# A change to a kernel

A Trainium2 kernel in raw Bass. Each change is traced through the code before it is run; then its result is given, and at the end why.

## The inputs

From the reference program:

~~~python
kernel_name = 'mk_macaron_d2_jaxref_r8_1c7373'
~~~

The reference program's inputs, by name, type and shape:

~~~text
L0_attn_x: float32 [8, 256, 128]
L0_attn_Wq: float32 [128, 128]
L0_attn_bq: float32 [128]
L0_attn_Wk: float32 [128, 128]
L0_attn_bk: float32 [128]
L0_attn_Wv: float32 [128, 128]
L0_attn_bv: float32 [128]
L0_attn_Wo: float32 [128, 128]
L0_attn_bo: float32 [128]
L0_attn_gamma: float32 [128]
L0_attn_beta: float32 [128]
L0_ffn_gate_w: float32 [8, 128]
L0_ffn_w1: float32 [8, 128, 448]
L0_ffn_w3: float32 [8, 128, 448]
L0_ffn_w2: float32 [8, 448, 128]
L1_attn_Wq: float32 [128, 128]
L1_attn_bq: float32 [128]
L1_attn_Wk: float32 [128, 128]
L1_attn_bk: float32 [128]
L1_attn_Wv: float32 [128, 128]
L1_attn_bv: float32 [128]
L1_attn_Wo: float32 [128, 128]
L1_attn_bo: float32 [128]
L1_ffn_W_r: float32 [128, 128]
L1_ffn_W_k: float32 [128, 128]
L1_ffn_W_v: float32 [128, 128]
L1_ffn_mu_r: float32 [128]
L1_ffn_mu_k: float32 [128]
~~~

## The kernel

This version passes the check below. Parts that the changes do not touch are left out, as marked.

~~~python
from contextlib import ExitStack
import numpy as np
import concourse.bass as bass
# ... lines 4 to 9 stand in the diff
ACT = mybir.ActivationFunctionType
AX_X = mybir.AxisListType.X
P = 128
B, S, D = 8, 256, 128
TILES = B * S // P
TPB = S // P
H = 16
HD = D // H
QH = P // 2
HG = 4
HR = H // HG
MW = HD * HR
E = 8
TOPK = 2
PAD = TILES // 2
PAIRS = TOPK * TILES
SLOT_TILES = (PAIRS * P + E * (P - 1)) // P
I = 448
NCH = 4
IC = I // NCH
DECAY = 0.95
EPS = 1e-5
SCALE = float(HD) ** -0.5
C_IDENT, C_MASK, C_BLOCK, C_QDECAY, C_HEAD, C_KDECAY, C_RANK = 0, 128, 256, 384, 512, 528, 529
# ... lines 34 to 39 left out
C_COLS = C_SPARE + SLOT_TILES
# ... lines 41 to 45 left out
def shape_constants():
    c = np.zeros((P, C_COLS), np.float32)
    p = np.arange(P)
    c[:, C_IDENT:C_IDENT + P] = np.eye(P)
    gap = p[None, :] - p[:, None]
# ... lines 51 to 57 stand in the diff
    c[:, C_LANE:C_LANE + P] = p[None, :]
    c[:, C_TILE_ROWS:C_TILE_ROWS + TILES] = P * np.arange(TILES)[None, :]
    c[:, C_LOWER:C_LOWER + E * E] = (np.arange(E)[None, :] < np.arange(E)[:, None]).reshape(1, E * E)
    c[:, C_PAIR:C_PAIR + 2 * PAIRS:2] = 1 + np.arange(PAIRS)[None, :]
    c[:, C_PAIR + 1:C_PAIR + 2 * PAIRS:2] = p[:, None]
    c[:, C_SPARE:C_SPARE + SLOT_TILES] = P + P * (PAIRS + np.arange(SLOT_TILES)[None, :]) + p[:, None]
    return c
# ... lines 65 to 70 stand in the diff
        def sb(name, shape, dt=F32):
            return ctx.enter_context(nc.sbuf_tensor(name, shape, dt))
        def sems(stage, names):
            return {n: ctx.enter_context(nc.semaphore(f"{stage}_{n}")) for n in names.split()}
        X = sb("X", [P, TILES, D])
        consts = sb("consts", [P, C_COLS])
        vecs = sb("vecs", [P, len(V_NAMES)])
        omu = sb("omu", [P, 2])
        rows = sb("rows", [P, len(R_NAMES), D])
        ones = sb("ones", [1, P])
        W = sb("W", [P, len(W_NAMES) + len(WT_NAMES), D])
        gateT = sb("gateT", [P, E])
        W1 = sb("W1", [P, E, I])
        W3 = sb("W3", [P, E, I])
        W2 = sb("W2", [IC, E, NCH, D])
        minus_i = sb("minus_i", [P, P], BF16)
        block_avg = sb("block_avg", [P, P])
        bn = sb("bn", [P, TILES, 6])
        mean = sb("mean", [P, TILES])
# ... lines 90 to 98 stand in the diff
        St = sb("St", [P, 2, D])
        qD = sb("qD", [P, 2, P])
        att = sb("att", [P, 4, HR, HG, P])
        amax = sb("amax", [P, 2, QH], BF16)
# ... lines 103 to 106 left out
        bk_decay = sb("bk_decay", [P, D])
        oT = sb("oT", [P, 2, S])
# ... lines 109 to 119 left out
        need = sb("need", [P, E])
# ... lines 121 to 134 left out
        source_now = sb("source_now", [P, 2, 1], U32)
        target_now = sb("target_now", [P, 2, 1], U32)
# ... lines 137 to 158 stand in the diff
        lane = consts[:, C_LANE:C_LANE + P]
        tile_rows = consts[:, C_TILE_ROWS:C_TILE_ROWS + TILES]
        lower = consts[:, C_LOWER:C_LOWER + E * E].rearrange("p (a b) -> p a b", a=E)
        spare_row = consts[:, C_SPARE:C_SPARE + SLOT_TILES]
        def vec(name):
            n = V_NAMES.index(name)
            return vecs[:, n:n + 1]
        def row(name):
# ... lines 167 to 173 stand in the diff
        norm_names = "xn xnT xT x_done stats "
        MO = {n: sems(n, norm_names + "lg lgT") for n in ("moe1", "moe2")}
        me = sems("moe", "rt exp both count seated claim lanes slots expert source target "
                  "source_now target_now xg_ps xs gu sg h hT_ps hT y ys")
        kept_done, gathered, scattered = ([ctx.enter_context(nc.semaphore(f"{n}{par}")) for par in range(2)]
                                          for n in ("kept_done", "gathered", "scattered"))
# ... lines 180 to 186 stand in the diff
            def turn(i):
                front(i * 2 + 2, 0)
# ... lines 189 to 204 left out
        def after(eng, sem, value):
            if not isinstance(value, int) or value > 0:
                eng.wait_ge(sem, value)
        def two_before(eng, sem, b, each=1):
            after(eng, sem, (b - 1) * each)
        def norm_vector(dve, turn, before):
            dve.wait_ge(*before)
            nc.vector.tensor_tensor(nrm[:, 3, :], bn[:, :, 1], bn[:, :, 4], ALU.add).then_inc(nm["mean"], 1)
            nc.vector.tensor_tensor(nrm[:, 4, :], bn[:, :, 1], bn[:, :, 4], ALU.subtract).then_inc(nm["mean"], 1)
# ... lines 214 to 218 left out
            nc.vector.tensor_scalar(nrm[:, 5, :], nrm[:, 5, :], 1.0 / D, EPS, ALU.mult, ALU.add).then_inc(nm["mean"], 1)
# ... lines 220 to 235 left out
        def front_vector(dve, s, b, par, m=None):
# ... lines 237 to 239 left out
            for j in range(TPB):
                t = b * TPB + j
                nc.vector.tensor_scalar(xn[:, par, j, :], X[:, t, :], mean[:, ds(t, 1)], nrm[:, 2, ds(t, 1)],
                                        ALU.subtract, ALU.mult).then_inc(s["xn"], 1)
        def front_tensor(pe, s, b, par, bank=0):
# ... lines 245 to 248 left out
        def front_scalar(act, s, b, par, bank=0):
            act.wait_ge(s["xnT"], b + 1)
            nc.scalar.copy(xT[:, par, 1:S + 1], ps[:, bank, 0:S]).then_inc(s["xT"], 1)
# ... lines 252 to 264 left out
        def moe_front_vector(dve, s, m, turn, before):
# ... lines 266 to 271 left out
            dve.wait_ge(s["lgT"], B)
# ... lines 273 to 327 left out
            v.tensor_tensor(claim[:, :, :, :], pair_parts[:, :, :].unsqueeze(3).broadcast_to(parts_of),
                            in_tile[:, :, :].unsqueeze(2).broadcast_to(parts_of), ALU.mult).then_inc(me["claim"], 1)
            for n in range(0, PAIRS, LANE_PIECE):
                v.tensor_tensor(lane_of[:, n:n + LANE_PIECE, :],
                                seat16[:, 1, n:n + LANE_PIECE].unsqueeze(2).broadcast_to([P, LANE_PIECE, P]),
                                lane16[:, :].unsqueeze(1).broadcast_to([P, LANE_PIECE, P]), ALU.is_equal).then_inc(me["lanes"], 1)
# ... lines 334 to 367 left out
        def dispatch_tensor(pe, s, m):
            pe.wait_ge(me["both"], m + 1)
            pe.wait_ge(s["xT"], B)
# ... lines 371 to 373 left out
            pe.wait_ge(s["lgT"], B)
            pe.wait_ge(me["claim"], m + 1)
            for n in range(PAIRS):
                if n % LANE_PIECE == 0:
                    pe.wait_ge(me["lanes"], (m * PAIRS + n) // LANE_PIECE + 1)
                last = nc.tensor.matmul(ps[:, 2, 0:2 * SLOT_TILES], lane_of[:, n, :],
                                        claim[:, n].rearrange("p k n -> p (k n)"), start=(n == 0), stop=(n == PAIRS - 1))
            last.then_inc(me["slots"], 1)
# ... lines 382 to 386 left out
        def slot_tiles(eng, step, drain, peel=1, spare=0):
# ... lines 388 to 405 left out
        def moe_pool(pool, s, m, kept, back):
            for par in range(2):
                pool.wait_ge(kept_done[par], (m + 1) * 16 * B // 2)
# ... lines 409 to 432 left out
        def moe_tensor(pe, m):
# ... lines 434 to 448 left out
            def turn_hidden(n, par):
                pe.wait_ge(me["h"], m * SLOT_TILES + n + 1)
                after(pe, me["hT"], m * SLOT_TILES + n - 1)
                for c in range(NCH):
                    last = nc.tensor.transpose(ps[0:IC, 4 + par, c * P:(c + 1) * P],
                                               hb[:, par, c * IC:(c + 1) * IC], ident)
                last.then_inc(me["hT_ps"], 1)
            def down(n, par):
                e = expert_of(n)
                pe.wait_ge(me["hT"], m * SLOT_TILES + n + 1)
                after(pe, me["ys"], m * SLOT_TILES + n)
                for c in range(NCH):
                    last = nc.tensor.matmul(ps[:, 6, 0:D], hT[:, par, c, :], W2[:, e, c, :],
                                            start=(c == 0), stop=(c == NCH - 1))
                last.then_inc(me["y"], 1)
# ... lines 464 to 479 left out
        def moe_scalar(act, m):
            def silu(n, par):
                act.wait_ge(me["gu"], m * SLOT_TILES + n + 1)
                after(act, me["h"], m * SLOT_TILES + n - 1)
                nc.scalar.activation(sg[:, par, :], ps[:, 2 * par, 0:I], ACT.Silu).then_inc(me["sg"], 1)
            def evict_hidden(n, par):
                act.wait_ge(me["hT_ps"], m * SLOT_TILES + n + 1)
                after(act, me["y"], m * SLOT_TILES + n - 1)
                nc.scalar.copy(hT[:, par].rearrange("p c t -> p (c t)"), ps[0:IC, 4 + par, :]).then_inc(me["hT"], 1)
            def evict_output(n, par):
                act.wait_ge(me["y"], m * SLOT_TILES + n + 1)
                after_moved(act, scattered, n - 2, par, m)
                nc.scalar.mul(ys[:, par, :], ps[:, 6, 0:D], 0.5).then_inc(me["ys"], 1)
# ... lines 493 to 504 left out
        def moe_vector(dve, s, m):
# ... lines 506 to 508 left out
            def hidden(n, par):
                dve.wait_ge(me["sg"], m * SLOT_TILES + n + 1)
                after(dve, me["hT_ps"], m * SLOT_TILES + n - 1)
                nc.vector.tensor_tensor(hb[:, par, :], sg[:, par, :], ps[:, 2 * par + 1, 0:I], ALU.mult).then_inc(me["h"], 1)
# ... lines 513 to 533 left out
            slot_tiles(dve, step, drain, peel=2, spare=AHEAD)
            for n in range(0, TILES, KEEP):
                dve.wait_ge(fetched[n // KEEP], 16 * TOPK * (m + 1))
                for k in range(TOPK):
                    for t in range(n, n + KEEP):
                        if k:
                            dve.wait_ge(s["x_done"], n * TOPK + t - n + 1)
# ... lines 541 to 544 left out
        def fetch_outputs(sp, s, m, back):
# ... lines 546 to 548 left out
            for n in range(0, TILES, KEEP):
                for k in range(TOPK):
                    sp.dma_start(yback[:, k, n:n + KEEP, :], by_token[:, k, n:n + KEEP, :]).then_inc(fetched[n // KEEP], 16)
        def rwkv_vector(dve, s, turn, before, stats):
            norm_vector(dve, turn, before)
            def heavy(b, par):
# ... lines 555 to 560 left out
                for k, mu in ((0, "L1_ffn_mu_r"), (1, "L1_ffn_mu_k")):
                    nc.vector.scalar_tensor_tensor(mixed[:, par, k, :], xT[:, par, 1:S + 1], vec(mu),
                                                   mixed[:, par, 2 + k, :], ALU.mult, ALU.add).then_inc(s["mix"], 1)
            def tail(b, par):
                dve.wait_ge(s["v"], b + 1)
                dve.wait_ge(s["rgate"], b + 1)
                nc.vector.scalar_tensor_tensor(rv[:, par, :], ps[:, 6 + par, 0:S], 0.5, rgate[:, par, :],
                                               ALU.mult, ALU.mult).then_inc(s["rv"], 1)
                dve.wait_ge(s["rv"], b + 1)
                update_batch(dve, s, b, rv[:, par, :], stats)
            batches(dve, lambda b, par: front_vector(dve, s, b, par), heavy, tail)
        def rwkv_scalar(act, s, turn):
# ... lines 573 to 576 left out
            def heavy(b, par):
                act.wait_ge(s["rk"], b + 1)
                two_before(act, s["rv"], b)
                nc.scalar.activation(rgate[:, par, :], ps[:, 2 + par, 0:S], ACT.Sigmoid).then_inc(s["rgate"], 1)
                two_before(act, s["v"], b)
                nc.scalar.activation(kact[:, par, 0, :], ps[:, 4 + par, 0:S], ACT.Relu).then_inc(s["krelu"], 1)
                act.wait_ge(s["krelu"], b + 1)
                nc.scalar.activation(kact[:, par, 1, :], kact[:, par, 0, :], ACT.Square).then_inc(s["kact"], 1)
            batches(act, front, heavy, nothing)
        def rwkv_tensor(pe, s, before):
# ... lines 587 to 595 left out
            def tail(b, par):
                pe.wait_ge(s["kact"], b + 1)
                for j in range(TPB):
                    last = nc.tensor.matmul(ps[:, 6 + par, j * P:(j + 1) * P], kact[:, par, 1, j * P:(j + 1) * P],
                                            w("L1_ffn_W_v"), start=True, stop=True)
                last.then_inc(s["v"], 1)
            batches(pe, lambda b, par: front_tensor(pe, s, b, par), heavy, tail)
        UNITS = {"L0_attn_": TPB, "L1_attn_": TPB * TPB}
        NBUF = 4
        def overlapped(eng, prologue, body, epilogue):
            prologue()
            for b in range(3):
                body(b, b % 2, False)
            with eng.Fori(1, B // 2 - 1) as i:
                body(i * 2 + 1, 1, False)
                body(i * 2 + 2, 0, False)
            body(B - 1, 1, True)
            epilogue()
        def has(b, back):
            return not isinstance(b, int) or b >= back
        def attn_tokens_tensor(pe, s, l, b, par):
            after(pe, s["vm"], b * TPB)
            if l == L0:
                after(pe, s["vfull"], b)
                after(pe, s["kd"], b)
# ... lines 621 to 628 stand in the diff
        def attn_v_tensor(pe, s, l, b, par):
            pe.wait_ge(s["xT"], b + 1)
            for j in range(TPB):
                last = nc.tensor.matmul(ps[:, 2, j * P:(j + 1) * P], xT[:, par, 1 + j * P:1 + (j + 1) * P], w(l + "Wv"),
                                        start=True, stop=True)
            if l == L0:
                last = nc.tensor.matmul(ps[:, 2, 2 * P:3 * P], xT[:, par, 1:1 + P], w(l + "Wk"), start=True, stop=True)
            last.then_inc(s["v_ps"], 1)
        def attn_tokens_scalar(act, s, b, par):
            two_before(act, s["v_ps"], b)
# ... lines 639 to 661 stand in the diff
            bias = row(l + "bv")
            for j in range(TPB):
                dst = Vm[:, par, j].rearrange("p (g r) (q d) -> p g (r q) d", r=HR, q=HR)[:, :, 0:HR * HR:HR + 1, :]
                src = ps[:, 2, j * P:(j + 1) * P].rearrange("p (g r d) -> p g r d", g=HG, r=HR)
                nc.vector.tensor_tensor(dst, src, bias.rearrange("p (g r d) -> p g r d", g=HG, r=HR),
                                        ALU.add).then_inc(s["vm"], 1)
            if l == L0:
                nc.vector.tensor_tensor(Vfull[:, par, :], ps[:, 2, 0:P], bias, ALU.add).then_inc(s["vfull"], 1)
                nc.vector.scalar_tensor_tensor(Kd[:, par, :], ps[:, 2, 2 * P:3 * P], k_decay, bk_decay[:, :],
                                               ALU.mult, ALU.add).then_inc(s["kd"], 1)
        def weigh_values(pe, s, par, keys, queries, buf, first, ready):
            for r in range(HR):
                pe.wait_ge(ready[r][0], ready[r][1])
                for g in range(HG):
                    last = nc.tensor.matmul(ps[g * MW:(g + 1) * MW, 7, queries * P:(queries + 1) * P],
                                            Vm[:, par, keys, g * HR + r, :], att[:, buf, r, g, :],
                                            start=(first and r == 0), stop=(r == HR - 1),
                                            skip_group_check=True)
            last.then_inc(s["av"], 1)
        L0 = "L0_attn_"
        def attn0_tensor(pe, s, before):
# ... lines 683 to 688 left out
            def values(b, par, u):
                n = b * TPB + u
                pe.wait_ge(s["vm"], b * TPB + TPB)
                pe.wait_ge(s["st"], b + 1)
                if u == 1:
                    pe.wait_ge(s["qd"], b + 1)
                    nc.tensor.matmul(ps[:, 7, P:2 * P], St[:, par, :], qD[:, par, :], start=True, stop=False,
                                     skip_group_check=True)
                weigh_values(pe, s, par, u, u, 2 * par + u, u == 0, [(s["at"], n * HR + r + 1) for r in range(HR)])
            def output(b, par):
                pe.wait_ge(s["oT"], b + 1)
                after(pe, s["x_done"], b)
                nc.tensor.matmul(ps[:, 0, 0:S], w(L0 + "Wo"), oT[:, par, :], start=True, stop=True).then_inc(s["yps"], 1)
# ... lines 702 to 711 left out
            def prologue():
                pe.wait_ge(*before)
# ... lines 714 to 726 stand in the diff
                scores(0, 1)
                if not last:
                    attn_tokens_tensor(pe, s, L0, b + 1, 1 - par)
                if has(b, 2):
                    turn_output(b - 2)
                scores(0, 2)
                state(b, par)
                scores(0, 3)
                if has(b, 1):
                    output(b - 1, 1 - par)
                if not last:
                    attn_qk_tensor(pe, s, L0, b + 1, 1 - par)
                scores(1, 0)
                if not last:
                    attn_v_tensor(pe, s, L0, b + 1, 1 - par)
# ... lines 742 to 750 stand in the diff
                values(B - 1, 1, 1)
                turn_output(B - 2)
                output(B - 1, 1)
                head_mean(B - 1)
                head_variance(B - 1)
                turn_output(B - 1)
            overlapped(pe, prologue, body, epilogue)
        def attn0_scalar(act, s, turn):
            norm_scalar(act, turn)
            def root(b):
                act.wait_ge(s["gv"], b + 1)
                nc.scalar.activation(gst[:, 6:7], gst[:, 5:6], ACT.Sqrt).then_inc(s["groot"], 1)
# ... lines 763 to 785 stand in the diff
            col = [gst[:, n:n + 1] for n in range(10)]
            def weights(b, par, u, r):
                n = b * TPB + u
                dve.wait_ge(s["sc"], n * HR + r + 1)
                after(dve, s["av"], n - NBUF + 1)
                v.tensor_tensor(att[:, 2 * par + u, r], ps[:, 3 + r, :].rearrange("p (g q) -> p g q", g=HG),
                                decay_mask.unsqueeze(1).broadcast_to([P, HG, P]), ALU.mult).then_inc(s["at"], 1)
            def channel_stats(b):
                dve.wait_ge(s["yps"], b + 1)
# ... lines 795 to 798 left out
                v.scalar_tensor_tensor(col[2], col[0], 0.5, vec(L0 + "bo"), ALU.mult, ALU.add).then_inc(s["ym"], 1)
                v.tensor_tensor(col[1], gbn[:, 1:2], gbn[:, 4:5], ALU.subtract).then_inc(s["ymv"], 1)
# ... lines 801 to 805 left out
            def deviation(b):
                dve.wait_ge(s["gm_ps"], b + 1)
                v.tensor_tensor(col[3], col[2], ps[:, 0, S:S + 1], ALU.subtract).then_inc(s["gm"], 1)
# ... lines 809 to 811 left out
            def scale_output(b):
# ... lines 813 to 818 left out
                v.tensor_tensor(col[8], col[7], vec(L0 + "gamma"), ALU.mult).then_inc(s["ab"], 1)
                dve.wait_ge(s["ab"], b * 3 + 2)
                v.scalar_tensor_tensor(col[2], col[8], col[9], vec(L0 + "beta"), ALU.mult, ALU.add).then_inc(s["ab"], 1)
                dve.wait_ge(s["ab"], b * 3 + 3)
                v.tensor_scalar(yT[:, :], ps[:, 0, 0:S], col[8], col[2], ALU.mult, ALU.add).then_inc(s["yn"], 1)
            def update(b):
                dve.wait_ge(s["ynT"], b + 1)
# ... lines 826 to 839 stand in the diff
                weights(b, par, 0, 2)
                dve.wait_ge(s["st_ps"], b + 1)
                v.tensor_tensor(St[:, par, :], ps[:, 7, S:S + P], block_diag, ALU.mult).then_inc(s["st"], 1)
                weights(b, par, 0, 3)
# ... lines 844 to 849 stand in the diff
                weights(b, par, 1, 2)
                if has(b, 1):
                    deviation(b - 1)
                weights(b, par, 1, 3)
                if has(b, 1):
                    scale_output(b - 1)
            def epilogue():
                update(B - 2)
# ... lines 858 to 862 left out
        L1 = "L1_attn_"
        NU = UNITS[L1]
        DVE_PARTS = 1
        POOL_PARTS = HR - DVE_PARTS
        def attn1_tensor(pe, s, before):
            def values(b, par, u):
                n = b * NU + u
                if u == 0:
                    after(pe, s["oT"], b)
                    pe.wait_ge(s["vm"], b * TPB + TPB)
# ... lines 873 to 875 left out
            def output(b, par):
                pe.wait_ge(s["oT"], b + 1)
                after(pe, s["x_done"], b)
                for j in range(TPB):
                    nc.tensor.matmul(ps[:, 0, j * P:(j + 1) * P], oT[:, par, j * P:(j + 1) * P], w(L1 + "Wo"),
                                     start=True, stop=False)
                    last = nc.tensor.matmul(ps[:, 0, j * P:(j + 1) * P], ones[:, :], row(L1 + "bo")[0:1, :],
                                            start=False, stop=True)
                last.then_inc(s["yps"], 1)
            def prologue():
                pe.wait_ge(*before)
# ... lines 887 to 902 stand in the diff
                    nc.tensor.matmul(ps[:, 3 + 2 * half + k, :], minus_i[:, :],
                                     amax[:, half, :].unsqueeze(1).broadcast_to([P, 2 * HG, QH]),
                                     start=False, stop=True, skip_group_check=True).then_inc(s["sub"], 1)
            def body(b, par, last):
                for u in range(NU):
                    n = b * NU + u
                    scores(b, par, u, 0)
                    if has(b, 1) or u:
                        subtract(n - 1, 1)
                    if u == 0 and not last:
                        attn_tokens_tensor(pe, s, L1, b + 1, 1 - par)
                    if u == 1 and not last:
# ... lines 915 to 921 stand in the diff
                    elif has(b, 1):
                        values(b - 1, 1 - par, u + 2)
                    if u == 0 and not last:
                        attn_qk_tensor(pe, s, L1, b + 1, 1 - par)
            def epilogue():
                subtract(B * NU - 1, 1)
                values(B - 1, 1, 2)
                values(B - 1, 1, 3)
                output(B - 1, 1)
            overlapped(pe, prologue, body, epilogue)
        def attn1_scalar(act, s, turn):
            norm_scalar(act, turn)
# ... lines 934 to 939 stand in the diff
                    act.wait_ge(s["sc"], n * HR + 2 * half + k + 1)
                    nc.scalar.copy(sc16[:, half, k, :], ps[:, 3 + 2 * half + k, :]).then_inc(s["sc16"], 1)
            def exponentials(n, u, half):
                after(act, s["av"], n - NBUF + 1)
                for k in range(2):
                    act.wait_ge(s["sub"], n * HR + 2 * half + k + 1)
                    nc.scalar.activation(att[:, u, 2 * k:2 * k + 2, :, half * QH:(half + 1) * QH].rearrange("p r g q -> p (r g) q"),
                                         ps[:, 3 + 2 * half + k, :].rearrange("p (h q) -> p h q", q=QH), ACT.Exp,
                                         scale=SCALE).then_inc(s["ex"], 1)
            def body(b, par, last):
                for u in range(NU):
                    n = b * NU + u
                    round_scores(n, 0)
                    if has(b, 1) or u:
                        exponentials(n - 1, (u - 1) % NBUF, 1)
                    if u == 0 and not last:
# ... lines 956 to 962 stand in the diff
            def epilogue():
                exponentials(B * NU - 1, NBUF - 1, 1)
                attn_out_scalar(act, s, L1, B - 1, 1)
            overlapped(act, prologue, body, epilogue)
        def attn1_pool(pool, s):
            def normalise(b, u):
                pool.wait_ge(s["rden"], b * NU + u + 1)
                for r in range(DVE_PARTS, HR):
                    nc.gpsimd.tensor_tensor(att[:, u, r], att[:, u, r], rden[:, u % 2, :].unsqueeze(1).broadcast_to([P, HG, P]),
# ... lines 972 to 984 stand in the diff
            def largest(n, half):
                m = n * 2 + half
                dve.wait_ge(s["sc16"], m * 2 + 2)
                v.tensor_tensor(hmax[:, half, 0:512], sc16[:, half, 0, :], sc16[:, half, 1, :], ALU.max).then_inc(s["hmax"], 1)
                for k, width in ((1, 256), (2, 128)):
                    dve.wait_ge(s["hmax"], m * 3 + k)
                    v.tensor_tensor(hmax[:, half, 0:width], hmax[:, half, 0:width], hmax[:, half, width:2 * width],
# ... lines 992 to 994 left out
                v.tensor_tensor(amax[:, half, :], hmax[:, half, 0:QH], hmax[:, half, QH:2 * QH], ALU.max).then_inc(s["mx"], 1)
            def sum_heads(n, u, half):
                dve.wait_ge(s["ex"], n * HR + 2 * half + 2)
# ... lines 998 to 1004 left out
            def normalise(n, u):
                dve.wait_ge(s["rden"], n + 1)
                for r in range(DVE_PARTS):
                    v.tensor_tensor(att[:, u, r], att[:, u, r], rden[:, u % 2, :].unsqueeze(1).broadcast_to([P, HG, P]),
                                    ALU.mult).then_inc(s["at"], 1)
            def update(b):
                dve.wait_ge(s["yps"], b + 1)
# ... lines 1012 to 1017 stand in the diff
                    front_vector(dve, s, b + 1, 1 - par)
                for u in range(NU):
                    n = b * NU + u
                    largest(n, 0)
                    if has(b, 1) or u >= 1:
                        sum_heads(n - 1, (u - 1) % NU, 0)
                    if has(b, 1) or u >= 2:
                        normalise(n - 2, (u - 2) % NU)
                    if u == 2 and not last:
                        values_vector(dve, s, L1, b + 1, 1 - par)
                    largest(n, 1)
# ... lines 1029 to 1034 stand in the diff
                n = B * NU - 1
                sum_heads(n, NU - 1, 0)
                normalise(n - 1, NU - 2)
                sum_heads(n, NU - 1, 1)
                invert(n, NU - 1)
                normalise(n, NU - 1)
                update(B - 1)
            overlapped(dve, prologue, body, epilogue)
        moe1, moe2, rwkv1, rwkv2 = MO["moe1"], MO["moe2"], RW["rwkv1"], RW["rwkv2"]
        attn0, attn1 = AT["attn0"], AT["attn1"]
        kept = [nc.dram_tensor(f"kept{n}", (TILES * P, D), F32, kind="Internal").ap() for n in range(2)]
        back = [nc.dram_tensor(f"back{n}", ((PAIRS + SLOT_TILES) * P, D), F32, kind="Internal").ap() for n in range(2)]
        block = ctx.enter_context(nc.Block())
        @block.sync
        def _(sp):
            for n in range(4):
                sp.dma_start(X[:, n * 4:(n + 1) * 4, :],
                             io["x"][n * 4 * P:(n + 1) * 4 * P, :].rearrange("(t p) d -> p t d", p=P)).then_inc(ld["x"], 16)
            sp.dma_start(gateT[:, :], io["gateT"]).then_inc(ld["small"], 16)
            sp.dma_start(rows[:, :, :], io["rows"].broadcast_to([P, len(R_NAMES), D])).then_inc(ld["small"], 16)
            for n, moe in enumerate((moe1, moe2)):
                keep_tokens(sp, moe, kept[n])
                if n == 0:
                    sp.dma_start(W1[:, :, :], io["w1"]).then_inc(ld["moe"], 16)
                    sp.dma_start(W3[:, :, :], io["w3"]).then_inc(ld["moe"], 16)
                    sp.dma_start(W2[:, :, :, :], io["w2"]).then_inc(ld["moe"], 16)
                    sp.dma_start(W[:, :, :], io["weights"]).then_inc(ld["w"], 16)
# ... lines 1062 to 1066 left out
            sp.wait_ge(final["stored"], 16 * B)
        @block.gpsimd
        def _(pool):
            nc.gpsimd.memset(ones[:, :], 1.0)
            nc.gpsimd.memset(all_ones[:, :], 1.0)
            nc.gpsimd.memset(run[:, :, 0:PAD, :], 0.0)
# ... lines 1073 to 1079 stand in the diff
        def _(dve):
            dve.wait_ge(ld["const"], 32)
            dve.wait_ge(su["zeros"], 1)
            nc.vector.tensor_scalar(omu[:, :], vecs[:, len(V_NAMES) - 2:], -1.0, 1.0, ALU.mult, ALU.add)
            nc.vector.tensor_copy(lane16[:, :], lane)
            nc.vector.tensor_copy(pair_parts[:, :, :], consts[:, C_PAIR:C_PAIR + 2 * PAIRS].rearrange("p (n k) -> p n k", k=2))
            nc.vector.tensor_scalar(minus_i[:, :], ident, -1.0, None, ALU.mult)
            nc.vector.tensor_scalar(block_avg[:, :], block_diag, 1.0 / HD, None, ALU.mult)
            dve.wait_ge(ld["small"], 32)
            nc.vector.tensor_scalar(bk_decay[:, :], row(L0 + "bk"), k_decay, None, ALU.mult).then_inc(su["consts"], 1)
            dve.wait_ge(su["consts"], 1)
            for t in range(TILES):
                dve.wait_ge(ld["x"], 16 * 4)
# ... lines 1093 to 1095 left out
            attn0_vector(dve, attn0, 1, (moe1["stats"], TILES))
            moe_front_vector(dve, moe2, 1, 2, (attn0["stats"], TILES))
            moe_vector(dve, moe2, 1)
            rwkv_vector(dve, rwkv1, 3, (moe2["stats"], TILES), True)
            attn1_vector(dve, attn1, 4, (rwkv1["stats"], TILES))
            rwkv_vector(dve, rwkv2, 5, (attn1["stats"], TILES), False)
        @block.scalar
# ... lines 1103 to 1108 stand in the diff
            attn0_scalar(act, attn0, 1)
            moe_front_scalar(act, moe2, 1, 2)
            moe_scalar(act, 1)
# ... lines 1112 to 1114 left out
        @block.tensor
        def _(pe):
            pe.wait_ge(ld["const"], 32)
            pe.wait_ge(ld["small"], 32)
            pe.wait_ge(su["consts"], 1)
            moe_front_tensor(pe, moe1, (su["stats"], TILES))
            dispatch_tensor(pe, moe1, 0)
# ... lines 1122 to 1127 stand in the diff
            moe_tensor(pe, 1)
            rwkv_tensor(pe, rwkv1, (moe2["stats"], TILES))
            attn1_tensor(pe, attn1, (rwkv1["stats"], TILES))
            rwkv_tensor(pe, rwkv2, (attn1["stats"], TILES))
def kernel(**inputs):
    import concourse.bacc as bacc
    from concourse.bass_utils import run_bass_kernel_spmd as run
    a = {n: np.asarray(v) for n, v in inputs.items()}
# ... lines 1136 to 1141 stand in the diff
        "gateT": a["L0_ffn_gate_w"].T,
        "w1": a["L0_ffn_w1"].transpose(1, 0, 2),
        "w3": a["L0_ffn_w3"].transpose(1, 0, 2),
        "w2": a["L0_ffn_w2"].reshape(E, NCH, IC, D).transpose(2, 0, 1, 3),
    }
    arrays = {n: np.ascontiguousarray(v) for n, v in arrays.items()}
    nc = bacc.Bacc("TRN2", target_bir_lowering=False, num_devices=1)
    io = {n: nc.dram_tensor(f"in_{n}", v.shape, mybir.dt.from_np(v.dtype), kind="ExternalInput").ap()
# ... lines 1150 to 1154 left out
~~~

## The check

Each version is built for the chip and then run in the instruction-level simulator with its race detector on. The run must end, and the outputs must be finite and agree with the reference within bounds. A version can fail by a data race, a semaphore race, a deadlock, NaN or inf, wrong values, a read of memory that it has not written, or a refusal by the build. The simulator fills memory that was never written with NaN and refuses most reads of bytes that still belong to an earlier tile.

## Change 1, to the kernel above

~~~diff
--- before.py
+++ after.py
@@ -4,6 +4,7 @@
 from concourse import mybir
 F32 = mybir.dt.float32
 BF16 = mybir.dt.bfloat16
+F16 = mybir.dt.float16
 I32 = mybir.dt.int32
 U32 = mybir.dt.uint32
 ALU = mybir.AluOpType
@@ -51,7 +52,7 @@
     c[:, C_MASK:C_MASK + P] = np.where(gap >= 0, DECAY ** np.maximum(gap, 0), 0.0)
     c[:, C_BLOCK:C_BLOCK + P] = p[:, None] // HD == p[None, :] // HD
     c[:, C_QDECAY:C_QDECAY + P] = DECAY ** (p[None, :] + 1.0)
-    c[:, C_HEAD:C_HEAD + H] = p[:, None] // HD == np.arange(H)[None, :]
+    c[:, C_HEAD:C_HEAD + HR] = p[:, None] % MW // HD == np.arange(HR)[None, :]
     c[:, C_KDECAY] = DECAY ** (P - 1.0 - p)
     c[:, C_RANK:C_RANK + E] = E - np.arange(E)[None, :]
     c[:, C_BEFORE:C_BEFORE + P] = p[:, None] < p[None, :]
@@ -65,6 +66,15 @@
 LANE_PIECE = 8
 KEEP = 4
 ROUNDER = 1.5 * 2.0 ** 23
+def copying_matrices():
+    c = np.zeros((P, 2, HG, 2, P), np.float16)
+    j = np.arange(MW)
+    for which, blocks in enumerate((((0, 1), (2, 3)), ((0, 2), (1, 3)))):
+        for g in range(HG):
+            for part in range(2):
+                for block in blocks[part]:
+                    c[g * MW + j, which, g, part, block * MW + j] = 1.0
+    return c
 ds = bass.ds
 def build(nc, io, out):
     with ExitStack() as ctx:
@@ -90,9 +100,11 @@
         nrm = sb("nrm", [P, 6, TILES])
         xn = sb("xn", [P, 2, TPB, D])
         xT = sb("xT", [P, 2, S + 1])
-        qT = sb("qT", [P, 2, S])
-        kT = sb("kT", [P, 2, S])
-        Qm = sb("Qm", [P, 2, HR, HG, S])
+        qk = sb("qk", [P, 2, 2, S])
+        qk_part = sb("qk_part", [P, 2, 2, 2, S], F16)
+        copying = sb("copying", [P, 2, HG, 2, P], F16)
+        K4 = sb("K4", [P, 2, HG, S], F16)
+        Q4 = sb("Q4", [P, 2, HR, HG, S], F16)
         Vm = sb("Vm", [P, 2, TPB, H, MW])
         Vfull = sb("Vfull", [P, 2, D])
         Kd = sb("Kd", [P, 2, D])
@@ -137,22 +149,22 @@
         pool_turn = sb("pool_turn", [1, 2])
         xg = sb("xg", [P, 2, D])
         xs = sb("xs", [P, 2, P])
-        sg = sb("sg", [P, 2, I])
-        hb = sb("hb", [P, 2, I])
-        hT = sb("hT", [IC, 2, NCH, P])
         ys = sb("ys", [P, 2, D])
-        yback = Qm.rearrange("p n r g s -> p (n r g s)")[:, 0:PAIRS * D].rearrange("p (k t d) -> p k t d", k=TOPK, d=D)
-        spare = Qm.rearrange("p n r g s -> p (n r g s)")[:, PAIRS * D:]
-        mixed = spare[:, 0:8 * S].rearrange("p (n k s) -> p n k s", n=2, s=S)
-        rgate = spare[:, 8 * S:10 * S].rearrange("p (n s) -> p n s", n=2)
-        kact = spare[:, 10 * S:14 * S].rearrange("p (n k s) -> p n k s", n=2, s=S)
-        rv = spare[:, 14 * S:16 * S].rearrange("p (n s) -> p n s", n=2)
+        roomy = att.rearrange("p n r g q -> p (n r g q)")
+        sg = roomy[:, PAIRS * D:PAIRS * D + 2 * I].rearrange("p (n i) -> p n i", n=2)
+        hb = roomy[:, PAIRS * D + 2 * I:PAIRS * D + 4 * I].rearrange("p (n i) -> p n i", n=2)
+        hT = roomy[0:IC, PAIRS * D + 4 * I:PAIRS * D + 4 * I + 2 * NCH * P].rearrange("p (n c t) -> p n c t", n=2, c=NCH)
+        yback = roomy[:, 0:PAIRS * D].rearrange("p (k t d) -> p k t d", k=TOPK, d=D)
+        mixed = roomy[:, 0:8 * S].rearrange("p (n k s) -> p n k s", n=2, s=S)
+        rgate = roomy[:, 8 * S:10 * S].rearrange("p (n s) -> p n s", n=2)
+        kact = roomy[:, 10 * S:14 * S].rearrange("p (n k s) -> p n k s", n=2, s=S)
+        rv = roomy[:, 14 * S:16 * S].rearrange("p (n s) -> p n s", n=2)
         ps = ctx.enter_context(nc.psum_tensor("ps", [P, 8, 512], F32))
         ident = consts[:, C_IDENT:C_IDENT + P]
         decay_mask = consts[:, C_MASK:C_MASK + P]
         block_diag = consts[:, C_BLOCK:C_BLOCK + P]
         q_decay = consts[:, C_QDECAY:C_QDECAY + P]
-        head_of = consts[:, C_HEAD:C_HEAD + H]
+        head_of = consts[:, C_HEAD:C_HEAD + HR]
         k_decay = consts[:, C_KDECAY:C_KDECAY + 1]
         rank = consts[:, C_RANK:C_RANK + E]
         before_me = consts[:, C_BEFORE:C_BEFORE + P]
@@ -167,7 +179,7 @@
             return rows[:, R_NAMES.index(name), :]
         def w(name):
             return W[:, (W_NAMES + WT_NAMES).index(name), :]
-        ld = sems("load", "const x small w moe")
+        ld = sems("load", "const x small w moe copying")
         su = sems("setup", "zeros consts stats")
         final = sems("final", "stored")
         nm = sems("norm", "mean var root newton ready")
@@ -180,7 +192,7 @@
         turned = [ctx.enter_context(nc.semaphore(f"turned{k}")) for k in range(2)]
         fetched = [ctx.enter_context(nc.semaphore(f"fetched{n}")) for n in range(TILES // KEEP)]
         RW = {n: sems(n, norm_names + "shift mix rk rgate krelu kact v rv") for n in ("rwkv1", "rwkv2")}
-        attn_names = norm_names + "qk_ps v_ps q k qm vm sc at av oT yps "
+        attn_names = norm_names + "qk_ps v_ps q lo copied qm k4 vm sc at av oT yps "
         AT = {"attn0": sems("attn0", attn_names + "vfull kd qd st_ps st ymv ym yvar gm_ps gm dev gv_ps gv groot grs ab yn ynT"),
               "attn1": sems("attn1", attn_names + "sc16 hmax mx sub ex den rden at_pool")}
         def batches(eng, front, heavy, tail):
@@ -621,8 +633,7 @@
             front_tensor(pe, s, b, par, 2)
         def attn_qk_tensor(pe, s, l, b, par):
             pe.wait_ge(s["xT"], b + 1)
-            after(pe, s["q"], b)
-            after(pe, s["k"], b)
+            after(pe, s["k4"], b * 2)
             x = xT[:, par, 1:S + 1]
             nc.tensor.matmul(ps[:, 1, 0:S], w(l + "Wq"), x, start=True, stop=True)
             nc.tensor.matmul(ps[:, 1, S:2 * S], w(l + "Wk"), x, start=True, stop=True).then_inc(s["qk_ps"], 1)
@@ -639,23 +650,45 @@
             front_scalar(act, s, b, par, 2)
         def attn_qk_scalar(act, s, l, b, par):
             act.wait_ge(s["qk_ps"], b + 1)
-            two_before(act, s["qm"], b, HR)
+            two_before(act, s["lo"], b)
             if l == L0:
                 two_before(act, s["qd"], b)
-            nc.scalar.activation(qT[:, par, :], ps[:, 1, 0:S], ACT.Identity, bias=vec(l + "bq")).then_inc(s["q"], 1)
+            two_before(act, s["copied"], b, ROUNDS)
+            for dst in (qk[:, par], qk_part[:, par, 0]):
+                for which, bias in ((0, "bq"), (1, "bk")):
+                    nc.scalar.activation(dst[:, which, :], ps[:, 1, which * S:(which + 1) * S], ACT.Identity,
+                                         bias=vec(l + bias)).then_inc(s["q"], 1)
+        def attn_parts_vector(dve, s, b, par):
+            dve.wait_ge(s["q"], b * 4 + 4)
+            two_before(dve, s["copied"], b, ROUNDS)
+            nc.vector.tensor_tensor(qk_part[:, par, 1], qk[:, par], qk_part[:, par, 0], ALU.subtract).then_inc(s["lo"], 1)
+        ROUNDS = 4
+        def copy_tensor(pe, s, b, par, n):
+            which = n // 2
+            pe.wait_ge(s["lo"], b + 1)
+            if n:
+                pe.wait_ge(s["qm"], b * 2 * HR + min(n, 2) * HR)
+                if n == 3:
+                    pe.wait_ge(s["k4"], b * 2 + 1)
+            for j in range(2):
+                for part in range(2):
+                    last = nc.tensor.matmul(ps[:, 1, j * S:(j + 1) * S], copying[:, which, n % 2 * 2 + j, part, :],
+                                            qk_part[:, par, part, which, :], start=(part == 0), stop=(part == 1))
+            last.then_inc(s["copied"], 1)
+        def copy_scalar(act, s, l, b, par, n):
+            act.wait_ge(s["copied"], b * ROUNDS + n + 1)
             two_before(act, s["sc"], b, UNITS[l] * HR)
-            nc.scalar.activation(kT[:, par, :], ps[:, 1, S:2 * S], ACT.Identity, bias=vec(l + "bk")).then_inc(s["k"], 1)
+            groups = slice(n % 2 * 2, n % 2 * 2 + 2)
+            if n < 2:
+                for r in range(HR):
+                    nc.scalar.activation(Q4[:, par, r, groups].rearrange("p g s -> p (g s)"), ps[:, 1, :], ACT.Identity,
+                                         scale=head_of[:, r:r + 1]).then_inc(s["qm"], 1)
+            else:
+                nc.scalar.copy(K4[:, par, groups].rearrange("p g s -> p (g s)"), ps[:, 1, :]).then_inc(s["k4"], 1)
         def attn_out_scalar(act, s, l, b, par):
             act.wait_ge(s["av"], b * UNITS[l] + UNITS[l])
             two_before(act, s["yps"], b)
             nc.scalar.copy(oT[:, par, :], ps[:, 7, 0:S]).then_inc(s["oT"], 1)
-        def queries_by_head(pool, s, l, b, par, parts):
-            pool.wait_ge(s["q"], b + 1)
-            two_before(pool, s["sc"], b, UNITS[l] * HR)
-            for r in parts:
-                heads = head_of.rearrange("p (g r) -> p r g", r=HR)[:, r, :]
-                nc.gpsimd.tensor_tensor(Qm[:, par, r], qT[:, par, :].unsqueeze(1).broadcast_to([P, HG, S]),
-                                        heads.unsqueeze(2).broadcast_to([P, HG, S]), ALU.mult).then_inc(s["qm"], 1)
         def values_vector(dve, s, l, b, par):
             dve.wait_ge(s["v_ps"], b + 1)
             two_before(dve, s["av"], b, UNITS[l])
@@ -714,13 +747,17 @@
                 attn_tokens_tensor(pe, s, L0, 0, 0)
                 attn_qk_tensor(pe, s, L0, 0, 0)
                 attn_v_tensor(pe, s, L0, 0, 0)
+                for n in range(ROUNDS):
+                    copy_tensor(pe, s, 0, 0, n)
             def body(b, par, last):
                 def scores(u, r):
-                    pe.wait_ge(s["qm"], b * HR + r + 1)
-                    pe.wait_ge(s["k"], b + 1)
+                    pe.wait_ge(s["qm"], b * 2 * HR + HR + r + 1)
+                    pe.wait_ge(s["k4"], b * 2 + 2)
                     after(pe, s["at"], (b * TPB + u - 1) * HR + r + 1)
-                    nc.tensor.matmul(ps[:, 3 + r, :], kT[:, par, u * P:(u + 1) * P],
-                                     Qm[:, par, r, :, u * P:(u + 1) * P], start=True, stop=True).then_inc(s["sc"], 1)
+                    for g in range(HG):
+                        last = nc.tensor.matmul(ps[:, 3 + r, g * P:(g + 1) * P], K4[:, par, g, u * P:(u + 1) * P],
+                                                Q4[:, par, r, g, u * P:(u + 1) * P], start=True, stop=True)
+                    last.then_inc(s["sc"], 1)
                 scores(0, 0)
                 if has(b, 1):
                     values(b - 1, 1 - par, 1)
@@ -742,9 +779,17 @@
                 scores(1, 1)
                 if has(b, 1):
                     head_mean(b - 1)
+                if not last:
+                    copy_tensor(pe, s, b + 1, 1 - par, 0)
                 scores(1, 2)
+                if not last:
+                    copy_tensor(pe, s, b + 1, 1 - par, 1)
                 scores(1, 3)
+                if not last:
+                    copy_tensor(pe, s, b + 1, 1 - par, 2)
                 values(b, par, 0)
+                if not last:
+                    copy_tensor(pe, s, b + 1, 1 - par, 3)
                 if has(b, 1):
                     head_variance(b - 1)
             def epilogue():
@@ -763,23 +808,22 @@
             def prologue():
                 attn_tokens_scalar(act, s, 0, 0)
                 attn_qk_scalar(act, s, L0, 0, 0)
+                for n in range(ROUNDS):
+                    copy_scalar(act, s, L0, 0, 0, n)
             def body(b, par, last):
                 if has(b, 1):
                     attn_out_scalar(act, s, L0, b - 1, 1 - par)
                 if not last:
                     attn_tokens_scalar(act, s, b + 1, 1 - par)
                     attn_qk_scalar(act, s, L0, b + 1, 1 - par)
+                    for n in range(ROUNDS):
+                        copy_scalar(act, s, L0, b + 1, 1 - par, n)
                 if has(b, 1):
                     root(b - 1)
             def epilogue():
                 attn_out_scalar(act, s, L0, B - 1, 1)
                 root(B - 1)
             overlapped(act, prologue, body, epilogue)
-        def attn0_pool(pool, s):
-            def body(b, par, last):
-                if not last:
-                    queries_by_head(pool, s, L0, b + 1, 1 - par, range(HR))
-            overlapped(pool, lambda: queries_by_head(pool, s, L0, 0, 0, range(HR)), body, lambda: None)
         def attn0_vector(dve, s, turn, before):
             norm_vector(dve, turn, before)
             v = nc.vector
@@ -826,14 +870,15 @@
                 update_batch(dve, s, b, ps[:, 0, 0:S])
             def prologue():
                 front_vector(dve, s, 0, 0)
+                attn_parts_vector(dve, s, 0, 0)
                 values_vector(dve, s, L0, 0, 0)
             def body(b, par, last):
                 if not last:
                     front_vector(dve, s, b + 1, 1 - par)
                 weights(b, par, 0, 0)
-                dve.wait_ge(s["q"], b + 1)
+                dve.wait_ge(s["q"], b * 4 + 1)
                 two_before(dve, s["av"], b, TPB)
-                v.tensor_tensor(qD[:, par, :], qT[:, par, P:S], q_decay, ALU.mult).then_inc(s["qd"], 1)
+                v.tensor_tensor(qD[:, par, :], qk[:, par, 0, P:S], q_decay, ALU.mult).then_inc(s["qd"], 1)
                 weights(b, par, 0, 1)
                 if has(b, 2):
                     update(b - 2)
@@ -844,6 +889,8 @@
                 weights(b, par, 1, 0)
                 if has(b, 1):
                     channel_stats(b - 1)
+                if not last:
+                    attn_parts_vector(dve, s, b + 1, 1 - par)
                 weights(b, par, 1, 1)
                 if not last:
                     values_vector(dve, s, L0, b + 1, 1 - par)
@@ -887,16 +934,22 @@
                 attn_tokens_tensor(pe, s, L1, 0, 0)
                 attn_qk_tensor(pe, s, L1, 0, 0)
                 attn_v_tensor(pe, s, L1, 0, 0)
+                for n in range(ROUNDS):
+                    copy_tensor(pe, s, 0, 0, n)
             def scores(b, par, u, half):
                 n = b * NU + u
                 keys, q0 = u % TPB * P, u // TPB * P + half * QH
                 for k in range(2):
-                    pe.wait_ge(s["qm"], b * HR + 2 * k + 2)
-                    pe.wait_ge(s["k"], b + 1)
+                    pe.wait_ge(s["qm"], b * 2 * HR + HR + 2 * k + 2)
+                    pe.wait_ge(s["k4"], b * 2 + 2)
                     after(pe, s["ex"], (n - 1) * HR + 2 * half + k + 1)
-                    nc.tensor.matmul(ps[:, 3 + 2 * half + k, :], kT[:, par, keys:keys + P],
-                                     Qm[:, par, 2 * k:2 * k + 2, :, q0:q0 + QH].rearrange("p r g q -> p (r g) q"),
-                                     start=True, stop=True, skip_group_check=True).then_inc(s["sc"], 1)
+                    by_group = ps[:, 3 + 2 * half + k, :].rearrange("p (r g q) -> p g r q", r=2, g=HG)
+                    for g in range(HG):
+                        last = nc.tensor.matmul(by_group[:, g], K4[:, par, g, keys:keys + P],
+                                                Q4[:, par, 2 * k:2 * k + 2, g, q0:q0 + QH],
+                                                start=(g == 0), stop=True,
+                                                skip_group_check=True)
+                    last.then_inc(s["sc"], 1)
             def subtract(n, half):
                 pe.wait_ge(s["mx"], n * 2 + half + 1)
                 for k in range(2):
@@ -915,7 +968,11 @@
                         attn_v_tensor(pe, s, L1, b + 1, 1 - par)
                     if u == 3 and has(b, 1):
                         output(b - 1, 1 - par)
+                    if u in (1, 2) and not last:
+                        copy_tensor(pe, s, b + 1, 1 - par, 2 * u - 2)
                     scores(b, par, u, 1)
+                    if u in (1, 2) and not last:
+                        copy_tensor(pe, s, b + 1, 1 - par, 2 * u - 1)
                     subtract(n, 0)
                     if u >= 2:
                         values(b, par, u - 2)
@@ -934,6 +991,8 @@
             def prologue():
                 attn_tokens_scalar(act, s, 0, 0)
                 attn_qk_scalar(act, s, L1, 0, 0)
+                for n in range(ROUNDS):
+                    copy_scalar(act, s, L1, 0, 0, n)
             def round_scores(n, half):
                 after(act, s["mx"], n * 2 + half - 1)
                 for k in range(2):
@@ -956,7 +1015,11 @@
                         attn_tokens_scalar(act, s, b + 1, 1 - par)
                     if u == 2 and has(b, 1):
                         attn_out_scalar(act, s, L1, b - 1, 1 - par)
+                    if u in (1, 2) and not last:
+                        copy_scalar(act, s, L1, b + 1, 1 - par, 2 * u - 2)
                     round_scores(n, 1)
+                    if u in (1, 2) and not last:
+                        copy_scalar(act, s, L1, b + 1, 1 - par, 2 * u - 1)
                     exponentials(n, u, 0)
                     if u == 0 and not last:
                         attn_qk_scalar(act, s, L1, b + 1, 1 - par)
@@ -972,13 +1035,11 @@
                                             ALU.mult).then_inc(s["at_pool"], 1)
             def body(b, par, last):
                 for u in range(NU):
-                    if not last:
-                        queries_by_head(pool, s, L1, b + 1, 1 - par, ((), (0, 1), (2,), (3,))[u])
                     if u:
                         normalise(b, u - 1)
                     elif has(b, 1):
                         normalise(b - 1, NU - 1)
-            overlapped(pool, lambda: queries_by_head(pool, s, L1, 0, 0, range(HR)), body, lambda: normalise(B - 1, NU - 1))
+            overlapped(pool, lambda: None, body, lambda: normalise(B - 1, NU - 1))
         def attn1_vector(dve, s, turn, before):
             norm_vector(dve, turn, before)
             v = nc.vector
@@ -1012,6 +1073,7 @@
                 update_batch(dve, s, b, ps[:, 0, 0:S])
             def prologue():
                 front_vector(dve, s, 0, 0)
+                attn_parts_vector(dve, s, 0, 0)
                 values_vector(dve, s, L1, 0, 0)
             def body(b, par, last):
                 if not last:
@@ -1029,6 +1091,8 @@
                     if has(b, 1) or u >= 1:
                         sum_heads(n - 1, (u - 1) % NU, 1)
                         invert(n - 1, (u - 1) % NU)
+                    if u == 0 and not last:
+                        attn_parts_vector(dve, s, b + 1, 1 - par)
                     if u == 3 and has(b, 1):
                         update(b - 1)
             def epilogue():
@@ -1073,7 +1137,6 @@
             nc.gpsimd.memset(xT[:, :, 0:1], 0.0)
             nc.gpsimd.memset(Vm[:, :, :, :, :], 0.0).then_inc(su["zeros"], 1)
             moe_pool(pool, moe1, 0, kept[0], back[0])
-            attn0_pool(pool, attn0)
             moe_pool(pool, moe2, 1, kept[1], back[1])
             attn1_pool(pool, attn1)
         @block.vector
@@ -1103,6 +1166,7 @@
         def _(act):
             act.dma_start(consts[:, :], io["consts"]).then_inc(ld["const"], 16)
             act.dma_start(vecs[:, :], io["vecs"]).then_inc(ld["const"], 16)
+            act.dma_start(copying[:, :, :, :, :], io["copying"]).then_inc(ld["copying"], 16)
             act.wait_ge(ld["const"], 32)
             moe_front_scalar(act, moe1, 0, 0)
             moe_scalar(act, 0)
@@ -1122,6 +1186,7 @@
             pe.wait_ge(ld["moe"], 48)
             moe_tensor(pe, 0)
             pe.wait_ge(ld["w"], 16)
+            pe.wait_ge(ld["copying"], 16)
             attn0_tensor(pe, attn0, (moe1["stats"], TILES))
             moe_front_tensor(pe, moe2, (attn0["stats"], TILES))
             dispatch_tensor(pe, moe2, 1)
@@ -1136,6 +1201,7 @@
     arrays = {
         "x": a["L0_attn_x"].reshape(B * S, D),
         "consts": shape_constants(),
+        "copying": copying_matrices(),
         "vecs": np.stack([a[n] for n in V_NAMES], axis=1),
         "rows": np.stack([a[n] for n in R_NAMES])[None],
         "weights": np.stack([a[n] for n in W_NAMES] + [a[n].T for n in WT_NAMES], axis=1),
~~~

### Trace

**Step 1. The diff in order.**
- Import: F16.
- `C_HEAD`: HR=4 columns, by `p % MW // HD`.
- `copying_matrices()`: fp16 [128,2,4,2,128].
- Buffers: qT, kT and Qm go; qk, qk_part, copying, K4 and Q4 come.
- sg, hb, hT, yback, mixed, rgate, kact and rv become views of `att`; `head_of` narrows.
- Semaphores: `k` goes; lo, copied, k4 and load `copying` come.
- `attn_qk_tensor` waits k4. `attn_qk_scalar` makes four q increments. New `attn_parts_vector`; new `copy_tensor` and `copy_scalar`, on bank 1. `queries_by_head` goes.
- attn0: scores become four matmuls per r, copies are interleaved, the pool stage goes, qD reads qk.
- attn1: scores use `by_group`, copies sit at u=1,2, the pool loses its queries.
- A DMA of `copying` on the ACT queue, a PE wait, a host array.

**Step 2. Sizes and views.** Per partition, the removed buffers hold 2048+2048+32768+3584+3584+4096 = 48128 bytes and the new ones 4·4096+16384 = 32768. Space shrinks. `att` has 4·4·4·128 = 8192 floats. yback ends at 4096, sg at 4992, hb at 5888, hT at 6912. rv ends at 16·256 = 4096. All views fit, and the MoE views are disjoint. Semaphores grow by five; the printed name lists total about 151 against the 256 on the core, of which some are reserved.

**Step 3. Is the arithmetic right?** For Q (which=0), hi goes to blocks 0,1 and lo to 2,3; for K, hi goes to 0,2 and lo to 1,3. The four blocks multiply hi·hi, hi·lo, lo·hi and lo·lo, whose sum is q·k. Each output row gets one nonzero term, so the PSUM value is an fp16 value and the fp16 eviction is exact. Row 32·block+j carries channel g·32+j, and `p % 32 // 8 == r` keeps head g·4+r, the old `(g r)` order. Precision is about 22 bits.

**Step 4. Do bank 1 accesses collide?** qk(b) writes it; ACT reads it four times, q reaching 4b+4; DVE parts waits `q, b * 4 + 4` and gives lo=b+1. Round 0 waits lo, so it follows every ACT read. Round 1 waits qm 8b+4, round 2 waits 8b+8, round 3 waits k4 2b+1. Those are the counts after rounds 0, 1 and 2 are evicted. qk(b+1) waits k4 2b+2, the eviction of round 3. With b=0 the values are 1, 4, 8, 1, 2; with b=7 they are 8, 60, 64, 15. Every handover on bank 1 is counted exactly. Within a round, j=1's start clears the bank's bits after j=0 has finished, and clears no data, as the Trainium skill's PSUM page states.

**Step 5. Reuse of the SBUF pairs.** qk[par] at b needs the readers of b−2: `two_before(act, s["lo"], b)` asks b−1, and qd covers qD in L0. qk_part needs copied (b−1)·4, asked by both ACT and DVE. Q4 and K4 need sc (b−1)·UNITS·HR, 8 or 16 per batch, and sc still rises once per bank. qD waits q 4b+1, and the first increment is qk's which=0. The new reads all have writers: rounds 0,1 fill Q4 groups 0,1 and 2,3, rounds 2,3 fill K4. Scores wait qm 8b+4+r+1 (the second round's r) and k4 2b+2.

**Step 6. Are the attn1 score banks ready for accumulation?** `subtract` adds with start=False, so every column's bit must be set. `start=(g == 0)` clears the bank once; g=1..3 find clear bits, overwrite and set them. A start on every g would have cleared the earlier groups; this line avoids it. `by_group[:, g]` is [128,2,64], step 256 in r, within one bank, matching rhs [128,2,64] and exp's `(r g) q` order. In attn0 nothing accumulates later, so start=True on every g is harmless.

**Step 7. Does attn0 deadlock?** Prologue: PE qk, ACT q×4, DVE parts, PE copy0, ACT evicts, and so on. DVE parts precedes `values_vector`, and PE's v needs only xT. Body b: PE issues qk(b+1) before scores(1,0), and copy0(b+1) after head_mean(b−1). DVE reaches parts(b+1) after weights(1,0) and channel_stats(b−1), whose yps came from output(b−1), already issued. copy1 and copy2 wait only on ACT. Could ACT be blocked? Its `root(b-1)` follows the four copies, and PE's head_variance follows copy3, so the orders agree. DVE's deviation needs head_mean, issued before copy0; `scale_output` is last on DVE. The last body skips all next-batch parts on all engines. No cycle appears in the printed lines.

**Step 8. Does attn1 deadlock?** At u=0, PE ends with qk(b+1), after values(b−1,2), whose normalise(n−2) DVE has issued by then. ACT ends with qk(b+1) after exponentials(n,0), and DVE's parts comes after largest(n,1). At u=1, PE runs scores(1,0), subtract(n0,1), v, copy0, scores(1,1), copy1; ACT runs round, exponentials(n0,1), copy0, round(n,1), copy1. Same order. At u=2, ACT's attn_out(b−1) needs values(b−1,3), issued at the end of PE's u=1. copy2 needs qm already given, and copy3 needs k4 from ACT's copy2, which precedes it. It moves forward.

**Step 9. Stage boundaries in `att`.** After moe1, DVE's first att write follows `moe1["stats"]` and sc; PE's hT and hb reads precede its own scores, and the Trainium skill says MATMULs complete in program order. attn0 to moe2: sg is written after gu, which PE issues after its last att read. yback comes by DMA; the waits in `fetch_outputs` are left out, but its region is disjoint from sg, hb and hT. moe2 to rwkv1: mixed overlaps yback, and `norm_vector` first waits moe2 stats, after all yback reads. rwkv1 to attn1: exponentials follow sub, then mx, then DVE past rwkv1 stats. attn1 to rwkv2: the pool's writes reach PE by at_pool, then av, oT, yps, stats.

**Step 10. Removed pool work and legality.** Nothing printed still waits on the pool's qm. `moe_pool` for m=1 opens with a kept_done wait that attn0's end feeds; its later lines are left out. The ACT `scale=head_of[:, r:r+1]` is a [128,1] operand; the DVE subtract takes fp32 and fp16 from SBUF at partition 0; matmul pairs are fp16 on both sides. `copying` is loaded before use by `pe.wait_ge(ld["copying"], 16)`, and the host array has its shape and dtype.

**Step 11. Weighing.** No fault was found in the printed lines. The riskiest new access is the `att` overlay, especially mixed over yback, closed by `dve.wait_ge(*before)` in `norm_vector`; next is bank 1, closed by `after(pe, s["k4"], b * 2)`. Left-out lines that alias `att` or use bank 1 remain a small risk. The forecast is a pass.

Verdict before the run: it passes the check (chance of passing: 86 in 100).

### Result

The version passed the check.

## Why change 1 passed

A near version was refused by the build:

~~~text
AssertionError: ran out of SBUF while allocating tensor hb (dt.float32[128, 2, 448]); need 3584B, have 1280B (base=228064, top=229344)
  line 1217, in kernel: build(nc, io, out)
  line 154, in build: hb = sb("hb", [P, 2, I])
  line 82, in sb: return ctx.enter_context(nc.sbuf_tensor(name, shape, dt))
~~~

From that version to this one:

~~~diff
--- before.py
+++ after.py
@@ -106,5 +106,4 @@
         K4 = sb("K4", [P, 2, HG, S], F16)
         Q4 = sb("Q4", [P, 2, HR, HG, S], F16)
-        roomy = sb("roomy", [P, PAIRS * D])
         Vm = sb("Vm", [P, 2, TPB, H, MW])
         Vfull = sb("Vfull", [P, 2, D])
@@ -151,9 +150,10 @@
         xg = sb("xg", [P, 2, D])
         xs = sb("xs", [P, 2, P])
-        sg = sb("sg", [P, 2, I])
-        hb = sb("hb", [P, 2, I])
-        hT = sb("hT", [IC, 2, NCH, P])
         ys = sb("ys", [P, 2, D])
-        yback = roomy[:, :].rearrange("p (k t d) -> p k t d", k=TOPK, d=D)
+        roomy = att.rearrange("p n r g q -> p (n r g q)")
+        sg = roomy[:, PAIRS * D:PAIRS * D + 2 * I].rearrange("p (n i) -> p n i", n=2)
+        hb = roomy[:, PAIRS * D + 2 * I:PAIRS * D + 4 * I].rearrange("p (n i) -> p n i", n=2)
+        hT = roomy[0:IC, PAIRS * D + 4 * I:PAIRS * D + 4 * I + 2 * NCH * P].rearrange("p (n c t) -> p n c t", n=2, c=NCH)
+        yback = roomy[:, 0:PAIRS * D].rearrange("p (k t d) -> p k t d", k=TOPK, d=D)
         mixed = roomy[:, 0:8 * S].rearrange("p (n k s) -> p n k s", n=2, s=S)
         rgate = roomy[:, 8 * S:10 * S].rearrange("p (n s) -> p n s", n=2)
@@ -682,5 +682,5 @@
             if n < 2:
                 for r in range(HR):
-                    nc.scalar.activation(Q4[:, par, r, groups].rearrange("p g s -> p (g s)"), ps[:, 1, :], ACT.Copy,
+                    nc.scalar.activation(Q4[:, par, r, groups].rearrange("p g s -> p (g s)"), ps[:, 1, :], ACT.Identity,
                                          scale=head_of[:, r:r + 1]).then_inc(s["qm"], 1)
             else:
@@ -948,5 +948,6 @@
                         last = nc.tensor.matmul(by_group[:, g], K4[:, par, g, keys:keys + P],
                                                 Q4[:, par, 2 * k:2 * k + 2, g, q0:q0 + QH],
-                                                start=True, stop=True, skip_group_check=True)
+                                                start=(g == 0), stop=True,
+                                                skip_group_check=True)
                     last.then_inc(s["sc"], 1)
             def subtract(n, half):
~~~

The place that could most easily have broken is SBUF space. `qk`, `qk_part`, `copying`, `K4` and `Q4` add 32768 bytes per partition, while `qT`, `kT` and `Qm` free 36864, which leaves 4096 to spare. `Qm` had also been the backing store of `yback`, `mixed`, `rgate`, `kact` and `rv`, so those need another home.

The near version gave them a separate `roomy = sb("roomy", [P, PAIRS * D])`, 4096 floats or 16384 bytes, and kept `sg`, `hb` and `hT` as allocations. The message shows the result: `hb` needs 3584 B and 1280 B remain.

This version keeps it right with `roomy = att.rearrange("p n r g q -> p (n r g q)")`. `att` already holds 8192 floats; `yback` ends at 4096, `sg` at 4992, `hb` at 5888 and `hT` at 6912. The separate 16384 bytes go, and so do 3584 + 3584 + 4096 = 11264 more.

The deciding rule, that allocations must fit below the top, comes from the message. Sharing is sound only because attention and the MoE and RWKV stages use `att` at different times, as with `dve.wait_ge(*before)` in `norm_vector`. The near version stopped at allocation, so its later lines were not run.

On a chip. No chip run of this version is shown, and a pass in the simulator leaves that open.

The trace in hindsight. Step 2 decided it: the removed buffers sum to 48128 bytes and the new ones to 32768, and the views end inside the 8192 floats of `att`. Step 9 then closed the time sharing. Two closures are thinner than they look: in step 9 the `yback` DMA is closed by being disjoint from `sg`, `hb` and `hT`, which does not order it after attention's reads of `att`, and those waits are left out; the `at_pool` wait on the tensor side is also left out. Step 10 rests on an unprinted part of `moe_pool` too. The pass settles these doubts for the simulator only.

To carry over. When a change deletes a large buffer that other stages had borrowed, add up in bytes both the new buffers and the new home of the borrowers. If they move onto another buffer, check each view's end and the wait that separates the stages.
